# A change to a kernel

A Trainium2 kernel in raw Bass for eight cores. Each change is traced through the code before it is run; then its result is given, and at the end why.

## The inputs

From the reference program:

~~~python
kernel_name = 'mk_prb_d1_jaxref_1024_49d7ec'
~~~

The reference program's inputs, by name, type and shape, before any split over the cores:

~~~text
L0_attn_x: float32 [8, 2048, 1024]
L0_attn_norm_w: float32 [1024]
L0_attn_v_w: float32 [1024, 1024]
L0_attn_v_b: float32 [1024]
L0_attn_mx_w: float32 [3200, 1024]
L0_attn_mx_b: float32 [3200]
L0_attn_h_w: float32 [1024, 1024]
L0_attn_h_b: float32 [1024]
L0_attn_gamma: float32 [2, 128]
L0_attn_beta: float32 [2, 128]
L0_attn_alpha_rb: float32 [1, 128]
L0_attn_beta_rb: float32 [1, 128]
L0_attn_xproj_w: float32 [96, 1024]
L0_attn_dt_w: float32 [1024, 64]
L0_attn_dt_b: float32 [1024]
L0_attn_A_log: float32 [1024, 16]
L0_attn_D_p: float32 [1024]
L0_ffn_gate_w: float32 [1024, 64]
L0_ffn_shared_gate_w: float32 [1024, 1]
L0_ffn_shared_gate_up_w: float32 [1024, 4096]
L0_ffn_shared_down_w: float32 [2048, 1024]
L0_ffn_expert_gate_up_w: float32 [64, 1024, 1024]
L0_ffn_expert_down_w: float32 [64, 512, 1024]
~~~

## The kernel

This version passes the check below. Parts that the changes do not touch are left out, as marked.

~~~python
import numpy as np
import ml_dtypes
import concourse.bass as bass
import concourse.mybir as mybir
from concourse.bass import IndirectOffsetOnAxis
from concourse.bass_utils import run_bass_kernel_spmd
from contextlib import ExitStack
F32 = mybir.dt.float32
BF16 = mybir.dt.bfloat16
U32 = mybir.dt.uint32
AF = mybir.ActivationFunctionType
OP = mybir.AluOpType
AX = mybir.AxisListType
NCORES = 8
B, L, D = 8, 2048, 1024
# ... lines 16 to 18 left out
E = 64
CAP = 512
# ... lines 21 to 25 left out
NO = L // 128
DROP = 65536.0
def _host_arrays(inputs):
# ... lines 29 to 52 left out
    a["xproj_wT"] = asc(np.asarray(inputs["L0_attn_xproj_w"], f32).T)
    a["dt_wT"] = asc(np.asarray(inputs["L0_attn_dt_w"], f32).T)
    a["dt_b"] = asc(np.asarray(inputs["L0_attn_dt_b"], f32).reshape(8, 128).T)
    a["A_log"] = asc(np.asarray(inputs["L0_attn_A_log"], f32).reshape(8, 128, NST)
                     .transpose(1, 0, 2).reshape(128, 8 * NST))
    a["D_p"] = asc(np.asarray(inputs["L0_attn_D_p"], f32).reshape(8, 128).T)
    a["gate_w"] = asc(np.asarray(inputs["L0_ffn_gate_w"], f32).reshape(8, 128, E).transpose(1, 0, 2)).reshape(128, 8 * E)
    a["sg_w"] = asc(np.asarray(inputs["L0_ffn_shared_gate_w"], f32).reshape(8, 128).T)
    a["sgu_w"] = asc(np.asarray(inputs["L0_ffn_shared_gate_up_w"], f32).reshape(8, 128, 2, 16, 128)
                     .transpose(3, 1, 0, 2, 4)).reshape(16 * 128, 8 * 256)
# ... lines 63 to 65 left out
    a["identity"] = np.eye(128, dtype=f32)
    a["identity_bf"] = np.eye(128, dtype=ml_dtypes.bfloat16)
    a["ones_f"] = np.ones((128, 128), f32)
# ... lines 69 to 75 stand in the diff
    ang = np.arange(L, dtype=np.float64)[:, None] * freqs[None, :]
    a["cos2"] = asc(np.concatenate([np.cos(ang).T, np.cos(ang).T], 0).astype(f32))
    a["sin2"] = asc(np.concatenate([-np.sin(ang).T, np.sin(ang).T], 0).astype(f32))
    return a
class Region:
    def __init__(self, tensor, start, words):
        self.t, self.off, self.end = tensor, start, start + words
    def raw(self, words):
        a = self.t[:, self.off:self.off + words]
        self.off += (words + 15) & ~15
        assert self.off <= self.end, (self.off, self.end)
        return a
    def f32(self, *shape):
        a = self.raw(int(np.prod(shape)))
        return a.rearrange("p (a c) -> p a c", a=shape[0]) if len(shape) == 2 else a
    def u32(self, *shape):
        return self.raw(int(np.prod(shape))).bitcast(U32)
    def bf(self, *shape):
        n = int(np.prod(shape))
        a = self.raw((n + 1) // 2).bitcast(BF16)[:, :n]
        return a.rearrange("p (a c) -> p a c", a=shape[0]) if len(shape) == 2 else a
def build_program():
# ... lines 98 to 101 left out
    def S(name):
        if name not in sem_table:
            sem_table[name] = spare.pop(0) if spare else stk.enter_context(nc.semaphore(name))
        return sem_table[name]
    din = {}
    def dram_in(name, shape, dt=F32):
        din[name] = nc.dram_tensor(name, list(shape), dt, kind="ExternalInput").ap()
        return din[name]
    x_own = dram_in("x_own", (L, D))
    for i in range(NCORES):
        dram_in(f"xr{i}", (1024, 2048))
    for nm, shp in [
# ... lines 114 to 117 left out
        ("xproj_wT", (D, 96)), ("dt_wT", (DTR, D)), ("dt_b", (128, 8)),
        ("A_log", (128, 8 * NST)), ("D_p", (128, 8)),
        ("gate_w", (128, 8 * E)), ("sg_w", (128, 8)), ("sgu_w", (16 * 128, 8 * 256)), ("sdown_w", (ISH, D)),
# ... lines 121 to 133 stand in the diff
    xn_own_d = dram_t("xn_own_d", (L, D), BF16)
    xn2T_d = dram_t("xn2T_d", (D, L))
    base_d = dram_t("base_d", (L, D))
    rT_d = dram_t("rT_d", (D, L))
    mxT_d = dram_t("mxT_d", (D, L), BF16)
    v_d = dram_t("v_d", (L, D), BF16)
    gtab_d = dram_t("gtab_d", (E * CAP, 1), U32)
    out_all = dram_t("out_all", (E * CAP, D), BF16)
    BC_d = dram_t("BC_d", (2 * NST, L))
    L_d = dram_t("L_d", (D, L))
    psum = stk.enter_context(nc.psum_tensor("psum", [128, 4096], F32))
    pb = [psum[:, i * 512:(i + 1) * 512] for i in range(8)]
    AR = 50688
    ar = stk.enter_context(nc.sbuf_tensor("ar", [128, AR], F32))
    def small(name, shape, dt=F32):
        return stk.enter_context(nc.sbuf_tensor(name, list(shape), dt))
# ... lines 150 to 158 left out
    c_iota64 = const("iota64_row", (128, 64))
# ... lines 160 to 184 left out
    s_gx = small("s_gx", (128, NO * 8), U32)
# ... lines 186 to 188 left out
    A = Region(ar, 0, AR)
    s_onesf = A.f32(128)
    s_onesb = c_onesb[:, :]
    s_tri = A.bf(128)
    s_before = A.bf(7, 128)
    s_gate = A.f32(8, E)
    s_gwc = A.bf(8, E)
    s_sgw = A.bf(8)
# ... lines 197 to 199 left out
    s_dtin = A.bf(L)
    s_xnT = A.bf(8, L)
    at_x2T = A.off
    s_x2T = A.bf(8, L)
    at_xc = A.off
    s_xc = [A.f32(8, 512) for _ in range(2)]
    at_x2c = A.off
# ... lines 207 to 209 left out
    s_xt = [A.bf(8, 256) for _ in range(4)]
    at_xn = A.off
    s_xn = [A.f32(D) for _ in range(3)]
    s_xn += [Region(ar, at_vw + q * D, D).f32(D) for q in range(4)]
# ... lines 214 to 221 stand in the diff
    s_dg = [A.f32(128) for _ in range(6)]
    s_m8 = A.f32(8, 8)
    s_m8o = A.f32(NO, 8)
    s_ixo = A.u32(NO * 8)
    s_ixf = A.f32(NO * 8)
    s_rep = A.f32(512)
    s_mask = [A.bf(8, E) for _ in range(2)]
    s_masko = A.bf(NO, E)
    s_bse = A.f32(E)
    s_e512 = A.f32(E)
    s_pf = s_rep
    s_V = A.f32(NO, E)
    s_sc = [A.f32(E) for _ in range(2)]
# ... lines 235 to 237 left out
    s_ws = A.f32(NO)
    s_sg = A.f32(NO)
# ... lines 240 to 245 stand in the diff
    s_sdw = o.bf(16, D)
    o = Region(ar, at_x2c, 4096)
    s_wgu = [o.bf(8, 256) for _ in range(4)]
# ... lines 249 to 271 stand in the diff
    turn = {}
    for what, i in SEQ:
        if what in ("XP", "V", "UP", "DN"):
# ... lines 275 to 279 left out
    UPS = [i for what, i in SEQ if what == "UP"]
    UPN = {i: u for u, i in enumerate(UPS)}
    with nc.Block() as block:
# ... lines 283 to 285 left out
        def store_ln(s, i):
            cols = slice(i * 512, (i + 1) * 512)
            s.wait_ge(S("x2_dve"), 8 * (i + 1))
            s.dma_start(out=xn2T_d.rearrange("(h p) t -> p h t", p=128)[:, :, cols], in_=s_x2c).then_inc(S("x2_out"), 16)
# ... lines 290 to 296 left out
            s.wait_ge(S("pair_free"), turn["DN", k] + 1)
            s.dma_start(out=base_d[k * 128:(k + 1) * 128, :], in_=s_bo[k % 2]).then_inc(S(f"bo_out{k % 2}"), 16)
# ... lines 299 to 305 stand in the diff
            for tt, src in consts:
                s.dma_start(out=tt[:, :], in_=src).then_inc(S("const_in"), 16)
            for tt, nm in late:
                s.dma_start(out=tt, in_=din[nm]).then_inc(S("const_in"), 16)
            s.dma_start(out=s_before, in_=din["before"].rearrange("p (b c) -> p b c", b=7)).then_inc(S("const_in"), 16)
            s.dma_start(out=s_gate, in_=din["gate_w"].rearrange("p (h e) -> p h e", h=8)).then_inc(S("const_in"), 16)
            for what, i in SEQ:
                if what == "ST":
                    for k in range(4 * i, 4 * i + 4):
                        if k >= 7:
                            s.wait_ge(S("xn_act"), k - 6)
                        s.dma_start(out=s_xn[k % 7], in_=x_own[k * 128:(k + 1) * 128, :]).then_inc(S(f"x_in{k % 7}"), 16)
                    if i == 0:
                        for q in range(2):
                            for h in range(2):
                                s.dma_start(out=s_xc[q][:, :, h * 256:(h + 1) * 256],
                                            in_=din["xr0"][(2 * q + h) * 128:(2 * q + h + 1) * 128, :].rearrange(
# ... lines 323 to 328 stand in the diff
                    if i >= 2:
                        s.wait_ge(S("pair_free"), turn["DN", i - 2] + 1)
                    s.dma_start(out=s_xb[i % 2], in_=x_own[i * 128:(i + 1) * 128, :]).then_inc(S(f"xb_in{i % 2}"), 16)
                    if i >= 1:
                        store_dn(s, i - 1)
            store_dn(s, NO - 1)
# ... lines 335 to 340 stand in the diff
        def _(g):
            g.dma_start(out=s_xt[0], in_=din["xr0"][0:128, :].rearrange("p (c t) -> p c t", c=8)).then_inc(S("xt_in0"), 16)
            g.dma_start(out=w_xp, in_=din["xproj_wT"].rearrange("(hc p) f -> p hc f", p=128)).then_inc(S("w_in"), 16)
# ... lines 344 to 353 stand in the diff
                if what == "R":
                    while loaded < min(64, 4 * i + 8):
                        if loaded >= 4:
                            g.wait_ge(S("r_pe"), loaded - 3)
                        b, q = divmod(loaded, 8)
                        g.dma_start(out=s_xt[loaded % 4], in_=din[f"xr{b}"][q * 128:(q + 1) * 128, :].rearrange(
                            "p (c t) -> p c t", c=8)).then_inc(S(f"xt_in{loaded % 4}"), 16)
                        loaded += 1
                elif what == "LN" and i == 3:
                    g.wait_ge(S("xn_act"), NO)
                    g.dma_start(out=s_vw, in_=din["v_wT"].rearrange("(c p) d -> p c d", p=128)).then_inc(S("vw_in"), 16)
                elif what == "DT" and i == 0:
                    g.wait_ge(S("x2_out"), 16 * 4)
                    g.wait_ge(S("x2_act"), 4)
# ... lines 368 to 370 left out
                elif what == "UP":
# ... lines 372 to 376 left out
                    u = 16 * hf + f + 3
                    if sd == 1 and 4 <= u < 32:
# ... lines 379 to 393 stand in the diff
            for h in range(8):
                mm = t.matmul(pb[6][:, 0:E], s_onesf, s_gate[:, h, :], start=(h == 0), stop=(h == 7))
            mm.then_inc(S("gm_pe"), 1)
            for what, i in SEQ:
                if what == "ST":
                    if i >= 2:
                        t.wait_ge(S("x2_dve"), 8 * (i - 1))
                    for k in range(4):
                        for m in range(3):
                            n = 12 * i + 3 * k + m
                            t.wait_ge(S("dg_act"), n + 1)
                            t.matmul(pb[3 * (i % 2) + m][:, k * 128:(k + 1) * 128], s_onesf, s_dg[n % 6],
                                     start=True, stop=True).then_inc(S("bc_pe"), 1)
                elif what == "R":
# ... lines 408 to 421 stand in the diff
                        count_pe(t, i - 1)
                elif what == "XP":
                    n = turn[what, i]
                    if i == 0:
                        t.wait_ge(S("w_in"), 16 * 4)
                        t.wait_ge(S("x2_dve"), 32)
                    free_pair(t, n)
                    t.wait_ge(S("x2_act"), i + 1)
# ... lines 430 to 432 left out
                    for h in range(8):
                        mm = t.matmul(b[0:32, :], w_xp[:, h, 64:96], s_x2T[:, h, i * 512:(i + 1) * 512], start=(h == 0), stop=(h == 7))
# ... lines 435 to 443 stand in the diff
                    t.wait_ge(S("xp_act"), i + 1)
                    for q in range(4):
                        n = turn[what, (i, q)]
                        free_pair(t, n)
                        for m in range(2):
                            mm = t.matmul(PAIR[n % 2][m][:, :], w_dt[0:64, 2 * q + m, :], s_dtin[0:64, i * 512:(i + 1) * 512],
                                          start=True, stop=True)
                        mm.then_inc(S("dt_pe"), 1)
                elif what == "V":
# ... lines 453 to 456 left out
                    for d in range(2):
# ... lines 458 to 461 left out
                        mm = t.matmul(out[:, :], s_onesb[0:1, :], w_vb[0:1, d * 512:(d + 1) * 512], start=False, stop=True)
                    mm.then_inc(S("v_pe"), 1)
                elif what == "UP":
# ... lines 465 to 470 left out
                    cols = slice(hf * 1024 + sd * 512, hf * 1024 + (sd + 1) * 512)
                    for m in range(2):
                        for h in range(8):
                            mm = t.matmul(PAIR[n % 2][m][:, :], s_wgu[u % 4][:, h, m * 128:(m + 1) * 128], s_xnT[:, h, cols],
                                          start=(h == 0), stop=(h == 7))
                    mm.then_inc(S("up_pe"), 1)
                elif what == "DN":
# ... lines 478 to 482 left out
                    for d in range(2):
                        for f in range(16):
                            mm = t.matmul(PAIR[n % 2][d][:, :], s_act[:, f, (i % 8) * 128:(i % 8 + 1) * 128],
                                          s_sdw[:, f, d * 512:(d + 1) * 512], start=(f == 0), stop=(f == 15))
# ... lines 487 to 503 stand in the diff
            a.activation(s_expA[:, :], A_log[:, :], AF.Exp)
            for what, i in SEQ:
                if what == "ST":
                    a.wait_ge(S("rr_dve"), i + 1)
                    c4 = slice(4 * i, 4 * i + 4)
                    a.activation(s_rs[:, 0:2 * NO].rearrange("p (a c) -> p a c", a=2)[:, :, c4], s_rr[:, :, c4], AF.Sqrt).then_inc(S("sq_act"), 1)
                    a.wait_ge(S("stat"), i + 1)
                    for k in range(4):
# ... lines 512 to 519 left out
                        a.activation(s_xnb[kt % 2], s_xn[kt % 7], AF.Identity, bias=s_nmr[:, kt:kt + 1],
                                     scale=s_rstd[:, kt:kt + 1]).then_inc(S("xn_act"), 1)
                        a.wait_ge(S("xn_act"), kt + 1)
                        a.dma_start(out=xn_own_d[kt * 128:(kt + 1) * 128, :], in_=s_xnb[kt % 2]).then_inc(S(f"xno_out{kt % 2}"), 16)
                elif what == "LN":
                    cols = slice(i * 512, (i + 1) * 512)
                    a.wait_ge(S("xnT_dve"), i + 1)
                    a.copy(s_xnT[:, :, cols], s_xc[i % 2]).then_inc(S("xnT_act"), 1)
                    a.wait_ge(S("x2_dve"), 8 * (i + 1))
                    a.copy(s_x2T[:, :, cols], s_x2c).then_inc(S("x2_act"), 1)
                elif what == "XP":
# ... lines 531 to 535 left out
                        a.wait_ge(S(f"bc_out{i % 2}"), 16 * (i // 2))
                    a.copy(s_bcs[i % 2][0:32], pbk[0:32, :]).then_inc(S("pair_free"), 1)
                    a.wait_ge(S("pair_free"), n + 1)
# ... lines 539 to 545 stand in the diff
                        a.wait_ge(S("dt_pe"), 4 * i + q + 1)
                        if q == 0 and i >= 2:
                            a.wait_ge(S("L_out"), 16 * (i - 1))
                        for m in range(2):
                            g8 = 2 * q + m
                            op = a.activation(s_xc[i % 2][:, g8, :], PAIR[n % 2][m][:, :], AF.Sigmoid, scale=-1.0,
# ... lines 552 to 558 left out
                elif what == "V":
# ... lines 560 to 568 left out
                    a.wait_ge(S("pair_free"), n + 1)
                    a.dma_start(out=v_d[i * 128:(i + 1) * 128, :], in_=s_vo[i % 2]).then_inc(S(f"v_out{i % 2}"), 16)
                elif what == "UP":
                    n = turn[what, i]
                    u = UPN[i]
                    a.wait_ge(S("up_pe"), u + 1)
                    if u >= 2:
                        a.wait_ge(S("pair_free"), turn["UP", UPS[u - 2]] + 1)
                    a.activation(s_s1[u % 2], PAIR[n % 2][0][:, :], AF.Silu).then_inc(S("up_act"), 1)
                elif what == "DN":
                    a.wait_ge(S(f"xb_in{i % 2}"), 16 * (i // 2 + 1))
                    a.activation(s_xb[i % 2], s_xb[i % 2], AF.Identity, bias=s_nmr[:, i:i + 1],
                                 scale=s_rp1[:, i:i + 1]).then_inc(S("xb_act"), 1)
                elif what == "FW":
# ... lines 583 to 592 left out
        def _(v):
# ... lines 594 to 596 left out
            v.tensor_scalar(s_ndtb[:, :], dt_b[:, :], -1.0, None, OP.mult).then_inc(S("ndtb"), 1)
# ... lines 598 to 601 left out
            v.scalar_tensor_tensor(s_gwc, pb[6][:, 0:E].unsqueeze(1).broadcast_to([128, 8, E]), -1.0 / D, s_gate,
                                   OP.mult, OP.add).then_inc(S("gwc"), 1)
            for what, i in SEQ:
                if what == "ST":
# ... lines 606 to 617 left out
                    v.tensor_scalar(s_tmp[:, c4], var, EPS, None, OP.add).then_inc(chain, 1)
# ... lines 619 to 623 left out
                    v.tensor_tensor(s_tmp[:, c4], var, s_rr[:, 0, c4], OP.mult).then_inc(chain, 1)
                    n += 1
                    v.wait_ge(chain, n)
                    v.tensor_scalar(s_tmp[:, c4], s_tmp[:, c4], EPS, None, OP.add).then_inc(chain, 1)
# ... lines 628 to 631 left out
                    v.tensor_scalar(s_rp1[:, c4], s_rstd[:, c4], 1.0, None, OP.add).then_inc(chain, 1)
                    n += 1
                    v.scalar_tensor_tensor(s_nmr[:, c4], mean, -1.0, s_rstd[:, c4], OP.mult, OP.mult).then_inc(S("stat"), 1)
                elif what == "LN":
# ... lines 636 to 639 left out
                    wide = [pb[bk + m][:, :].unsqueeze(1).broadcast_to([128, 8, 512]) for m in range(2)]
                    v.tensor_tensor(x, x, wide[0], OP.mult).then_inc(chain, 1)
                    n += 1
                    v.wait_ge(chain, n)
                    v.tensor_tensor(x, x, wide[1], OP.add).then_inc(S("xnT_dve"), 1)
                    v.wait_ge(S("xnT_dve"), i + 1)
                    if i:
                        v.wait_ge(S("x2_out"), 16 * i)
                        v.wait_ge(S("x2_act"), i)
                    for h in range(8):
# ... lines 650 to 656 stand in the diff
                    for j in range(8):
                        v.max(m8[:, j, :], pl[:, j * E:(j + 1) * E]).then_inc(chain, 1)
                    n += 8
                    v.wait_ge(chain, n)
                    for j in range(8):
                        v.match_replace(s_rep[:, j * E:(j + 1) * E], m8[:, j, :], pl[:, j * E:(j + 1) * E], -3e38).then_inc(chain, 1)
                        if i < 2:
                            v.max_index(s_ixo[:, (8 * i + j) * 8:(8 * i + j + 1) * 8], m8[:, j, :],
                                        pl[:, j * E:(j + 1) * E]).then_inc(chain, 1)
# ... lines 666 to 669 left out
                    v.tensor_tensor(mask, s_rep.rearrange("p (j e) -> p j e", j=8), pl[:, :].rearrange("p (j e) -> p j e", j=8),
                                    OP.not_equal).then_inc(S("r_mask"), 1)
# ... lines 672 to 676 left out
                elif what == "UP":
# ... lines 678 to 685 left out
                    v.tensor_tensor(s_act[:, f, sd * 512:(sd + 1) * 512], s_s1[u % 2], PAIR[nn % 2][1][:, :],
                                    OP.mult).then_inc(S("pair_free"), 1)
                elif what == "DN":
# ... lines 689 to 691 left out
                    if i == 0:
                        v.wait_ge(S("sg_act"), 1)
                    if i >= 2:
                        v.wait_ge(S(f"bo_out{i % 2}"), 16 * (i // 2))
                    for d in range(2):
                        cols = slice(d * 512, (d + 1) * 512)
                        op = v.scalar_tensor_tensor(s_bo[i % 2][:, cols], PAIR[nn % 2][d][:, :], s_sg[:, i:i + 1],
                                                    s_xb[i % 2][:, cols], OP.mult, OP.add)
                    op.then_inc(S("pair_free"), 1)
                elif what == "FB":
                    v.wait_ge(S("cnt_pe"), 14)
                    v.reduce_sum(s_bse, pb[0][:, :].rearrange("p (j e) -> p e j", j=8), AX.X).then_inc(S("base_dve"), 1)
                    v.tensor_copy(s_ixf, s_ixo).then_inc(chain, 1)
# ... lines 705 to 726 stand in the diff
                        q = 8 * i + j
                        if j >= 2:
                            v.wait_ge(chain, n - 1)
                        v.scalar_tensor_tensor(s_sc[j % 2], c_iota64[:, :], s_ixf[:, q:q + 1], s_V[:, i, :],
                                               OP.is_equal, OP.mult, accum_out=s_slot[:, q:q + 1]).then_inc(chain, 1)
                        n += 1
                    v.wait_ge(chain, n)
                    v.tensor_copy(s_gx[:, 8 * i:8 * i + 8], s_slot[:, 8 * i:8 * i + 8]).then_inc(S("gx"), 1)
                elif what == "FW":
                    v.scalar_tensor_tensor(s_nb, s_m8o[:, :, 0], -1.0, s_rstd, OP.mult, OP.mult).then_inc(S("nb_dve"), 1)
# ... lines 737 to 740 left out
                    v.tensor_tensor(s_e8, s_e8, s_ws.unsqueeze(2).broadcast_to([128, NO, 8]), OP.mult).then_inc(chain, 1)
                    n += 1
                    v.wait_ge(chain, n)
                    v.scalar_tensor_tensor(s_w8[:, :], s_slot, DROP, s_e8.rearrange("p k j -> p (k j)"),
                                           OP.is_lt, OP.mult).then_inc(chain, 1)
                    n += 1
    A = Region(ar, 0, AR)
# ... lines 748 to 769 left out
    GU = [(pb[0], pb[1]), (pb[2], pb[3])]
    TB = [pb[4], pb[7]]
    EO = [pb[5], pb[6]]
# ... lines 773 to 777 left out
    with nc.Block() as block:
# ... lines 779 to 795 left out
        def gather(g, last, ex):
            if ex >= 2:
                g.wait_ge(S("et_pe"), 4 * (ex - 1))
            for sb in range(4):
                gc = ex * 4 + sb
                g.indirect_dma_start(s_braw[ex % 2][:, sb, :], None, xn_own_d, IndirectOffsetOnAxis(s_gtT[:, gc:gc + 1], 0),
                                     bounds_check=last, oob_is_err=False).then_inc(S(f"braw_in{ex % 2}"), 16)
        def rows_T(t, r):
# ... lines 804 to 808 left out
            for h in range(8):
                mm = t.transpose(TB[r % 2][:, h * 64:(h + 1) * 64].bitcast(BF16),
                                 s_braw[ex % 2][:, sb, h * 128:(h + 1) * 128], c_identb[:, :])
            mm.then_inc(S("et_pe"), 1)
# ... lines 813 to 837 left out
        def gated(v, r):
# ... lines 839 to 843 left out
            v.tensor_tensor(s_eact[ex % 2][:, ic, :], s_es1[r % 2], GU[r % 2][1][:, :], OP.mult).then_inc(S("es_dve"), 1)
# ... lines 845 to 866 left out
        def _(g):
            last = g.to_reg(L - 1)
# ... lines 869 to 884 left out
        def _(t):
            for half in range(2):
# ... lines 887 to 889 left out
                t.transpose(pb[4][:, 0:128], s_gtraw.bitcast(F32), c_ident[:, :]).then_inc(S("gt_pe"), 1)
# ... lines 891 to 893 left out
            for r in range(NU + 4):
                ex, ic = divmod(r, 4)
                if r < NU:
# ... lines 897 to 901 left out
                    for m in range(2):
                        for h in range(8):
                            mm = t.matmul(GU[r % 2][m][:, :], s_wg[ex % 2][:, h, m * 512 + ic * 128:m * 512 + (ic + 1) * 128],
                                          s_bufT[ex % 2][:, h, :], start=(h == 0), stop=(h == 7))
                        mm.then_inc(S("eg_pe"), 1)
                if r >= 4:
# ... lines 908 to 911 left out
                    for d in range(2):
                        if q:
                            t.wait_ge(S("eo_act"), 2 * q - 1 + d)
                        for i in range(4):
                            mm = t.matmul(EO[d][:, :], s_eact[e % 2][:, i, ic * 128:(ic + 1) * 128],
                                          s_wd[e % 2][:, i, d * 512:(d + 1) * 512], start=(i == 0), stop=(i == 3))
                        mm.then_inc(S("ed_pe"), 1)
# ... lines 919 to 956 left out
        def _(v):
            for half in range(2):
                v.wait_ge(S("gt_pe"), half + 1)
                v.tensor_copy(s_gtT[:, half * 128:(half + 1) * 128].bitcast(F32), pb[4][:, 0:128]).then_inc(S("gt_sb"), 1)
            for r in range(NU):
                ph, c2, nn, g, col = scan_step(r)
                st = r // 4
                if nn == 0:
# ... lines 965 to 970 left out
                    v.tensor_scalar(s_ya[:, g, :], s_du[:, g, :], D_p[:, g8:g8 + 1], None, OP.mult).then_inc(S("scan_du"), 1)
                    v.scalar_tensor_tensor(s_du[:, g, :], s_L[:, g, :], -1.0, s_du[:, g, :],
                                           OP.mult, OP.mult).then_inc(S("scan_du"), 1)
# ... lines 974 to 977 left out
                v.tensor_tensor(s_xB, s_du[:, g, :], s_bB[st % 2], OP.mult).then_inc(S("scan_xB"), 1)
# ... lines 979 to 983 left out
                v.tensor_tensor_scan(s_hh, s_dA[r % 4], s_xB, init, OP.mult, OP.add).then_inc(S("scan_h"), 1)
# ... lines 985 to 987 left out
                v.tensor_tensor(s_hy, s_hh, s_bC[st % 2], OP.mult).then_inc(S("scan_hy"), 1)
# ... lines 989 to 993 left out
                v.tensor_tensor(s_ya[:, g, :], s_ya[:, g, :], s_hy, OP.add).then_inc(S("scan_ya"), 1)
            gated(v, NU - 1)
    A = Region(ar, 0, AR)
# ... lines 997 to 1043 left out
    SB = psum[:, 0:2048]
    PU, PH, PC, PT = pb[4], pb[5], pb[6], pb[7]
# ... lines 1046 to 1050 left out
    for G in range(5):
# ... lines 1052 to 1060 left out
    with nc.Block() as block:
        def load_g(s, G):
            s.dma_start(out=s_mxT[0], in_=mxT_d.rearrange("(g p) t -> p g t", p=128)[
                :, :, G * 512:(G + 1) * 512]).then_inc(S("mxg_in"), 16)
# ... lines 1065 to 1069 left out
        def _(s):
# ... lines 1071 to 1077 left out
            for cc in range(4):
                if cc:
                    s.wait_ge(S("rot"), 4 * cc)
                s.dma_start(out=s_csn, in_=din["cos2"][:, cc * 512:(cc + 1) * 512]).then_inc(S("cs_in"), 16)
                s.dma_start(out=s_sn2, in_=din["sin2"][:, cc * 512:(cc + 1) * 512]).then_inc(S("cs_in"), 16)
# ... lines 1083 to 1121 left out
        def _(g):
# ... lines 1123 to 1128 left out
            last = g.to_reg(E * CAP - 1)
# ... lines 1130 to 1133 left out
            for k in range(NO):
                for m in range(2):
# ... lines 1136 to 1138 left out
                    for j in range(4):
                        g.indirect_dma_start(s_crow[q % 3][:, j, :], None, out_all,
                                             IndirectOffsetOnAxis(s_gx[:, 8 * k + 4 * m + j:8 * k + 4 * m + j + 1], 0),
                                             bounds_check=last, oob_is_err=False).then_inc(S(f"crow_in{q % 3}"), 16)
        @block.tensor
        def _(t):
            for q in range(NP1):
# ... lines 1146 to 1154 left out
                for h in range(8):
                    w = w_z[:, h, :] if fb == 0 else w_r[:, h, (fb - 1) * 128:fb * 128]
                    mm = t.matmul(pb[q % 4][:, :], w, s_mxT[tc % 2][:, h, :], start=(h == 0), stop=(h == 7))
                mm.then_inc(S("p1_pe"), 1)
            for what, i in ORDER:
                if what == "SC":
# ... lines 1161 to 1170 left out
                    for lo in range(0, (i + 1) * 128, 512):
                        hi = min(lo + 512, (i + 1) * 128)
# ... lines 1173 to 1175 left out
                        mm = t.matmul(SB[:, lo:hi], s_aT[:, qc], s_bT[:, lo:hi], start=False, stop=True)
                    mm.then_inc(S("sc_pe"), 1)
                elif what == "TR":
                    t.wait_ge(S("pbf"), i + 1)
                    for b in range(TBN[i + 1] - TBN[i]):
# ... lines 1181 to 1183 left out
                        for kb in range(8 * b, min(8 * b + 8, i + 1)):
                            mm = t.transpose(PT[:, (kb % 8) * 64:(kb % 8 + 1) * 64].bitcast(BF16),
                                             s_pbf[:, kb * 128:(kb + 1) * 128], c_identb[:, :])
                        mm.then_inc(S("at_pe"), 1)
                elif what == "AV":
# ... lines 1189 to 1191 left out
                    for d in range(8):
# ... lines 1193 to 1195 left out
                        for kb in range(nk):
                            q0 = max(0, kb - 4 * i) * 128
                            mm = t.matmul(pb[d % 4][:, q0:512], s_vv[:, kb, d * 128:(d + 1) * 128], s_at[:, kb, q0:512],
                                          start=(kb == 0), stop=(kb == nk - 1))
                        mm.then_inc(S("av_pe"), 1)
                elif what == "UH":
                    G, b = divmod(i, 4)
                    if b == 0:
                        t.wait_ge(S("mxg_in"), 16 * (G + 1))
                        t.wait_ge(S("hro"), 8 * (G + 1))
# ... lines 1206 to 1209 left out
                    for d in range(2):
# ... lines 1211 to 1232 left out
                        for j in range(8):
                            mm = t.matmul(PC[:, :], s_wdg[:, j, :], s_crow[(2 * i + j // 4) % 3][:, j % 4, cols],
                                          start=(j == 0), stop=(j == 7))
                        mm.then_inc(S("cmb_pe"), 1)
        @block.scalar
        def _(a):
            for q in range(NP1):
                tc, fb = divmod(q, 9)
                a.wait_ge(S("p1_pe"), q + 1)
                if fb == 0:
                    if tc:
                        a.wait_ge(S("qk"), 2 * tc)
                    a.activation(s_z1, pb[q % 4][:, :], AF.Silu, bias=mx_b[:, 8:9]).then_inc(S("p1_act"), 1)
# ... lines 1246 to 1365 left out
def kernel(**inputs):
# ... lines 1367 to 1376 left out
    for c in range(NCORES):
# ... lines 1378 to 1381 left out
        before = np.zeros((128, 7, 128), ml_dtypes.bfloat16)
# ... lines 1383 to 1389 left out
~~~

## The check

Each version is built for the chip and then run in the instruction-level simulator with its race detector on. The run must end, and the outputs must be finite and agree with the reference within bounds. A version can fail by a data race, a semaphore race, a deadlock, NaN or inf, wrong values, a read of memory that it has not written, or a refusal by the build. The simulator fills memory that was never written with NaN and refuses most reads of bytes that still belong to an earlier tile. The race detector takes semaphore waits and drains, with what follows from them, as order. Queue order serves between TensorE's matmuls and transposes, except in the row-tile case below; on another engine it does not order a compute instruction's write after an earlier compute instruction's read, whatever the distance. It also counts as data races, when nothing orders them, two engines on one PSUM bank and 32-partition quadrant, reads included; two matmuls from different row tiles of one tiling mode into one bank and quadrant; and two Pool instructions in which different Q7 cores both read or both write the same 16 partitions, the cores being counted from each operand's start partition. A wait on an engine's compute instruction covers its earlier compute instructions. Most reads of SBUF or PSUM bytes last written under another tensor's name are refused, padding included.

## Change 1, to the kernel above

~~~diff
--- before.py
+++ after.py
@@ -69,7 +69,7 @@
     a["ones_bf"] = np.ones((128, 128), ml_dtypes.bfloat16)
     a["tri_excl_bf"] = np.triu(np.ones((128, 128), f32), 1).astype(ml_dtypes.bfloat16)
     a["diagmask_bf"] = np.triu(np.full((128, 128), -1e30, f32), 1).astype(ml_dtypes.bfloat16)
-    a["tokid"] = (np.arange(NO)[None, :] * 128 + np.arange(128)[:, None]).astype(np.uint32)
+    a["row1"] = np.arange(1, 129, dtype=f32).reshape(128, 1)
     a["iota64_row"] = np.broadcast_to(np.arange(64, dtype=f32), (128, 64)).copy()
     half = ZDIM // 2
     freqs = np.exp(np.arange(half, dtype=np.float64) * (-np.log(10000.0) / half))
@@ -121,13 +121,12 @@
         ("egu_w", (E, D, 2 * IEXP)), ("edown_w", (E, IEXP, D)),
         ("identity", (128, 128)), ("ones_f", (128, 128)),
         ("iota64_row", (128, 64)), ("mxb_row", (1, MXF)), ("hb_row", (1, D)),
-        ("cos2", (128, L)), ("sin2", (128, L)), ("cpool", (128, 8)),
+        ("cos2", (128, L)), ("sin2", (128, L)), ("cpool", (128, 8)), ("row1", (128, 1)),
     ]:
         dram_in(nm, shp)
     for nm, shp in [("tri_excl_bf", (128, 128)), ("ones_bf", (128, 128)), ("identity_bf", (128, 128)), ("diagmask_bf", (128, 128)),
                     ("before", (128, 7 * 128))]:
         dram_in(nm, shp, BF16)
-    dram_in("tokid", (128, NO), U32)
     y_out = nc.dram_tensor("y", [L, D], F32, kind="ExternalOutput").ap()
     def dram_t(name, shape, dt=F32):
         return nc.dram_tensor(name, list(shape), dt).ap()
@@ -214,8 +213,7 @@
     s_xnb = [A.bf(D) for _ in range(2)]
     s_bn = [A.f32(2, 6) for _ in range(2)]
     s_mv = A.f32(NO, 2)
-    s_tok = A.u32(NO)
-    s_none = A.u32(E * CAP // 128)
+    s_row1 = A.f32(1)
     s_rr = A.f32(2, NO)
     s_tmp = A.f32(NO)
     at_dg = A.off
@@ -240,6 +238,13 @@
     s_bcs = [A.f32(512) for _ in range(2)]
     s_vo = [a.bitcast(BF16) for a in s_bcs]
     s_s1 = [Region(ar, at_dg, 512).f32(512), s_gate.rearrange("p h e -> p (h e)")]
+    o = Region(ar, at_xn, 3072)
+    s_oh = []
+    for _ in range(2):
+        s_oh.append((o.bf(32, 16), o.bf(32, 32), o.bf(32, 32), o.bf(32, 16)))
+    s_tab = Region(ar, at_xn + 256, 1024).f32(1024)
+    o = Region(ar, at_x2c, 4096)
+    s_hi, s_lo, s_rnd = [o.f32(NO, E) for _ in range(3)]
     o = Region(ar, at_xc, 8192)
     s_act = o.bf(16, 1024)
     o = Region(ar, at_x2T, 8192)
@@ -249,23 +254,23 @@
     o = Region(ar, at_vw, 4096)
     s_xb = [o.f32(D) for _ in range(2)]
     s_bo = [o.f32(D) for _ in range(2)]
-    late = [(s_onesf, "ones_f"), (s_tri, "tri_excl_bf"), (s_tok, "tokid")]
+    late = [(s_onesf, "ones_f"), (s_tri, "tri_excl_bf"), (s_row1, "row1")]
     NC = len(consts) + len(late) + 2
     SEQ = []
     SEQ += [("ST", 0), ("ST", 1), ("LN", 0), ("R", 0), ("ST", 2), ("LN", 1), ("R", 1), ("ST", 3), ("LN", 2), ("LN", 3)]
-    SEQ += [("XP", tc) for tc in range(4)] + [("G", 0)]
+    SEQ += [("P", 0)] + [("XP", tc) for tc in range(4)] + [("G", 0)]
     main = []
     for tc in range(4):
         main += [("DT", tc)] + [("V", 4 * tc + i) for i in range(4)]
     for hf in range(2):
         main += [("UP", (hf, f, s)) for f in range(16) for s in range(2)]
         main += [("DN", 8 * hf + k) for k in range(8)]
-    side = [("R", g) for g in range(2, 16)] + [("FB", 0)] + [("F", k) for k in range(NO)] + [("FW", 0)]
-    due = [3 * (g + 1) for g in range(14)] + [44] + [46 + k for k in range(NO)] + [64]
+    side = [(3 * (g + 1), ("R", g + 2)) for g in range(14)] + [(44, ("FB", 0))] + [(46 + k, ("F", k)) for k in range(NO)]
+    side += [(1 + n, ("T", divmod(n, NO))) for n in range(2 * NO)] + [(64, ("FW", 0))]
+    side.sort(key=lambda d: d[0])
     for i, m in enumerate(main):
-        while side and due[0] <= i:
-            SEQ.append(side.pop(0))
-            due.pop(0)
+        while side and side[0][0] <= i:
+            SEQ.append(side.pop(0)[1])
         SEQ.append(m)
     assert not side
     PAIR = [(pb[1], pb[2]), (pb[3], pb[4])]
@@ -299,7 +304,7 @@
         def count_pe(t, i):
             t.wait_ge(S("r_mask"), i + 1)
             if i == 2:
-                t.wait_ge(S("x2_dve"), 32)
+                t.wait_ge(S("sg_act"), 1)
             t.matmul(pb[0][:, :], s_before[:, i // 2 - 1, :], s_mask[i % 2], start=(i == 2), stop=(i == 15)).then_inc(S("cnt_pe"), 1)
         @block.sync
         def _(s):
@@ -323,6 +328,13 @@
                                                 "p (c t) -> p c t", c=8)).then_inc(S(f"xc_in{q}"), 16)
                 elif what == "LN":
                     store_ln(s, i)
+                elif what == "T" and i[1] == NO - 1:
+                    h = i[0]
+                    s.wait_ge(S("tab_dve"), h + 1)
+                    for e in range(8):
+                        s.dma_start(out=gtab_d.rearrange("(g e p i) x -> e p g (i x)", g=8, e=8, p=16)[e][:, 4 * h:4 * h + 4, :],
+                                    in_=s_tab.bitcast(U32).rearrange("p (g c) -> p g c", g=4)[
+                                        e * 16:(e + 1) * 16, :, e * 32:(e + 1) * 32]).then_inc(S("tab_out"), 16)
                 elif what == "DN":
                     if i == 0:
                         s.wait_ge(S("v_pe"), NO)
@@ -335,6 +347,7 @@
             for p in range(2):
                 s.wait_ge(S(f"bo_out{p}"), 16 * 8)
             s.wait_ge(S("x2_out"), 16 * 4)
+            s.wait_ge(S("tab_out"), 16 * 16)
             for p in range(2):
                 s.wait_ge(S(f"xno_out{p}"), 16 * 8)
         @block.gpsimd
@@ -344,10 +357,6 @@
             g.dma_start(out=w_dt[0:64], in_=din["dt_wT"].rearrange("r (c f) -> r c f", c=8)).then_inc(S("w_in"), 16)
             g.dma_start(out=s_sgw, in_=din["sg_w"]).then_inc(S("w_in"), 16)
             g.dma_start(out=w_vb[0:1], in_=din["v_b"]).then_inc(S("w_in"), 16)
-            last = g.to_reg(E * CAP - 1)
-            g.memset(s_none, L).then_inc(S("none_set"), 1)
-            g.wait_ge(S("none_set"), 1)
-            g.dma_start(out=gtab_d.rearrange("(p i) x -> p (i x)", p=128), in_=s_none).then_inc(S("none_out"), 16)
             g.wait_ge(S("const_in"), 16 * NC)
             loaded = 1
             for n, (what, i) in enumerate(SEQ):
@@ -379,15 +388,6 @@
                         g.wait_ge(S("up_pe"), 2 * (u - 3))
                         g.dma_start(out=s_wgu[u % 4], in_=din["sgu_w"][(u % 16) * 128:(u % 16 + 1) * 128, :].rearrange(
                             "p (c f) -> p c f", c=8)).then_inc(S(f"wgu_in{u % 4}"), 16)
-                elif what == "F":
-                    g.wait_ge(S("gx"), i + 1)
-                    if i == 0:
-                        g.wait_ge(S("none_out"), 16)
-                    for j in range(8):
-                        g.indirect_dma_start(gtab_d, IndirectOffsetOnAxis(s_gx[:, 8 * i + j:8 * i + j + 1], 0),
-                                             s_tok[:, i:i + 1], None, bounds_check=last,
-                                             oob_is_err=False).then_inc(S("gtab_out"), 16)
-            g.wait_ge(S("gtab_out"), 128 * NO)
         @block.tensor
         def _(t):
             t.wait_ge(S("const_in"), 16 * NC)
@@ -408,14 +408,16 @@
                     if i < 2:
                         t.wait_ge(S("gwc"), 1)
                     else:
-                        t.wait_ge(S("r_mask"), i - 1)
+                        t.wait_ge(S("r_mask"), i)
+                    if i == 1:
+                        t.wait_ge(S("r_mask"), 1)
                     for q in range(4):
                         c = 4 * i + q
                         t.wait_ge(S(f"xt_in{c % 4}"), 16 * (c // 4 + 1))
                         for sub in range(2):
                             j = 2 * q + sub
                             for h in range(8):
-                                mm = t.matmul(pb[6 + i % 2][:, j * E:(j + 1) * E], s_xt[c % 4][:, h, sub * 128:(sub + 1) * 128],
+                                mm = t.matmul(pb[7][:, j * E:(j + 1) * E], s_xt[c % 4][:, h, sub * 128:(sub + 1) * 128],
                                               s_gwc[:, h, :], start=(h == 0), stop=(h == 7))
                         mm.then_inc(S("r_pe"), 1)
                     if i >= 3:
@@ -435,9 +437,10 @@
                     mm.then_inc(S("xp_pe"), 1)
                 elif what == "G":
                     t.wait_ge(S("xnT_act"), 4)
+                    t.wait_ge(S("x2_dve"), 32)
                     for k in range(NO):
                         for h in range(8):
-                            mm = t.matmul(pb[5][:, k:k + 1], s_xnT[:, h, k * 128:(k + 1) * 128], s_sgw[:, h:h + 1],
+                            mm = t.matmul(pb[0][:, k:k + 1], s_xnT[:, h, k * 128:(k + 1) * 128], s_sgw[:, h:h + 1],
                                           start=(h == 0), stop=(h == 7))
                     mm.then_inc(S("g_pe"), 1)
                 elif what == "DT":
@@ -487,17 +490,32 @@
                     mm.then_inc(S("dn_pe"), 1)
                 elif what == "FB":
                     count_pe(t, 15)
+                elif what == "P":
+                    t.wait_ge(S("r_mask"), 2)
+                    t.wait_ge(S("x2_dve"), 32)
                     for k in range(NO):
-                        if k == 0:
-                            t.wait_ge(S("sg_act"), 1)
-                        if k == 8:
-                            t.wait_ge(S("base_dve"), 1)
-                        out = pb[5 if k < 8 else 0][:, (k % 8) * E:(k % 8 + 1) * E]
+                        out = pb[5 + k // 8][:, (k % 8) * E:(k % 8 + 1) * E]
                         mm = t.matmul(out, s_tri, s_masko[:, k, :], start=True, stop=(k == 0))
                         for j in range(k):
                             mm = t.matmul(out, s_onesb, s_masko[:, j, :], start=False, stop=(j == k - 1))
                         if k % 8 == 7:
                             mm.then_inc(S("pos_pe"), 1)
+                elif what == "T":
+                    h, k = i
+                    n = NO * h + k
+                    hi, lo, lov, hik = s_oh[n % 2]
+                    t.wait_ge(S("oh_dve"), n + 1)
+                    if h and k == 0:
+                        t.wait_ge(S("tab_dve"), h)
+                    for g in range(4):
+                        out = psum[:, 2560 + g * 256:2560 + (g + 1) * 256]
+                        e8 = slice(8 * g, 8 * g + 8)
+                        mm = t.matmul(out, hi[:, e8, :].rearrange("p e c -> p (e c)"), lov[:, e8, :].rearrange("p e c -> p (e c)"),
+                                      start=(k == 0), stop=False)
+                        if k:
+                            mm = t.matmul(out, hik[:, e8, :].rearrange("p e c -> p (e c)"),
+                                          lo[:, e8, :].rearrange("p e c -> p (e c)"), start=False, stop=(k == NO - 1))
+                    mm.then_inc(S("tab_pe"), 1)
         @block.scalar
         def _(a):
             a.wait_ge(S("const_in"), 16 * NC)
@@ -539,7 +557,7 @@
                     a.dma_start(out=BC_d[:, i * 512:(i + 1) * 512], in_=s_bcs[i % 2][0:32]).then_inc(S(f"bc_out{i % 2}"), 16)
                 elif what == "G":
                     a.wait_ge(S("g_pe"), 1)
-                    a.activation(s_sg, pb[5][:, 0:NO], AF.Sigmoid).then_inc(S("sg_act"), 1)
+                    a.activation(s_sg, pb[0][:, 0:NO], AF.Sigmoid).then_inc(S("sg_act"), 1)
                 elif what == "DT":
                     for q in range(4):
                         n = turn[what, (i, q)]
@@ -650,7 +668,7 @@
                         v.scalar_tensor_tensor(s_x2c[:, h, :], x[:, h, :], norm_w[:, h:h + 1], pb[bk + 2][:, :],
                                                OP.mult, OP.mult).then_inc(S("x2_dve"), 1)
                 elif what == "R":
-                    pl = pb[6 + i % 2]
+                    pl = pb[7]
                     m8 = s_m8 if i >= 2 else s_m8o[:, 8 * i:8 * i + 8, :]
                     mask = s_mask[i % 2] if i >= 2 else s_masko[:, 8 * i:8 * i + 8, :]
                     v.wait_ge(S("r_pe"), 4 * (i + 1))
@@ -705,22 +723,74 @@
                     n += 1
                     v.wait_ge(S("base_dve"), 1)
                     for b in range(2):
-                        pos = pb[5 if b == 0 else 0][:, :].rearrange("p (j e) -> p j e", j=8)
                         pf = s_pf.rearrange("p (j e) -> p j e", j=8)
                         V = s_V[:, 8 * b:8 * b + 8, :]
-                        v.wait_ge(S("pos_pe"), b + 1)
                         v.wait_ge(chain, n)
-                        v.tensor_tensor(pf, pos, s_bse.unsqueeze(1).broadcast_to([128, 8, E]), OP.add).then_inc(chain, 1)
+                        v.tensor_tensor(pf, V, s_bse.unsqueeze(1).broadcast_to([128, 8, E]), OP.add).then_inc(chain, 1)
                         n += 1
                         v.wait_ge(chain, n)
                         v.tensor_scalar(pf, pf, float(CAP), DROP, OP.is_ge, OP.mult).then_inc(chain, 1)
                         n += 1
                         v.wait_ge(chain, n)
-                        v.tensor_tensor(pf, pf, pos, OP.add).then_inc(chain, 1)
+                        v.tensor_tensor(V, pf, V, OP.add).then_inc(chain, 1)
                         n += 1
                         v.wait_ge(chain, n)
-                        v.tensor_tensor(V, pf, s_e512.unsqueeze(1).broadcast_to([128, 8, E]), OP.add).then_inc(chain, 1)
+                        v.tensor_tensor(V, V, s_e512.unsqueeze(1).broadcast_to([128, 8, E]), OP.add).then_inc(chain, 1)
                         n += 1
+                elif what == "P":
+                    for b in range(2):
+                        v.wait_ge(S("pos_pe"), b + 1)
+                        v.tensor_copy(s_V[:, 8 * b:8 * b + 8, :], pb[5 + b].rearrange("p (j e) -> p j e", j=8)).then_inc(chain, 1)
+                    n += 2
+                    v.wait_ge(S("x2_out"), 16 * 4)
+                    v.wait_ge(S("x2_act"), 4)
+                    v.wait_ge(chain, n)
+                    v.tensor_scalar(s_rnd, s_V, -15.5, 1.0 / 32.0, OP.add, OP.mult).then_inc(chain, 1)
+                    n += 1
+                    v.wait_ge(chain, n)
+                    v.tensor_scalar(s_rnd, s_rnd, 8388608.0, None, OP.add).then_inc(chain, 1)
+                    n += 1
+                    v.wait_ge(chain, n)
+                    v.tensor_scalar(s_hi, s_rnd, -8388608.0, None, OP.add).then_inc(chain, 1)
+                    n += 1
+                    v.wait_ge(chain, n)
+                    v.scalar_tensor_tensor(s_lo, s_hi, -32.0, s_V, OP.mult, OP.add).then_inc(chain, 1)
+                    n += 1
+                    v.tensor_scalar(s_rnd, s_masko, -100.0, 100.0, OP.mult, OP.add).then_inc(chain, 1)
+                    n += 1
+                    v.wait_ge(chain, n)
+                    v.tensor_tensor(s_hi, s_hi, s_rnd, OP.add).then_inc(S("pos_dve"), 1)
+                    v.wait_ge(S("pos_dve"), 1)
+                    v.wait_ge(S("xn_act"), NO)
+                elif what == "T":
+                    h, k = i
+                    q = NO * h + k
+                    hi, lo, lov, hik = s_oh[q % 2]
+                    e32 = slice(32 * h, 32 * h + 32)
+                    if q >= 2:
+                        v.wait_ge(S("tab_pe"), q - 1)
+                    if h and k == 0:
+                        v.wait_ge(S("tab_out"), 16 * 8)
+                    v.tensor_tensor(hi, s_hi[:, k, e32].unsqueeze(2).broadcast_to([128, 32, 16]),
+                                    c_iota64[:, 0:16].unsqueeze(1).broadcast_to([128, 32, 16]), OP.is_equal).then_inc(chain, 1)
+                    v.tensor_tensor(lo, s_lo[:, k, e32].unsqueeze(2).broadcast_to([128, 32, 32]),
+                                    c_iota64[:, 0:32].unsqueeze(1).broadcast_to([128, 32, 32]), OP.is_equal).then_inc(chain, 1)
+                    n += 2
+                    v.wait_ge(chain, n)
+                    v.tensor_scalar(hik, hi, 128.0 * k, None, OP.mult).then_inc(chain, 1)
+                    n += 1
+                    v.wait_ge(chain, n)
+                    v.tensor_scalar(lov, lo, s_row1[:, 0:1], None, OP.mult).then_inc(S("oh_dve"), 1)
+                    if k == NO - 1:
+                        tb = psum[:, 2560:3584]
+                        v.wait_ge(S("tab_pe"), q + 1)
+                        v.tensor_scalar(s_tab, tb, 0.0, float(L + 1), OP.is_equal, OP.mult).then_inc(chain, 1)
+                        n += 1
+                        v.wait_ge(chain, n)
+                        v.scalar_tensor_tensor(s_tab, tb, -1.0, s_tab, OP.add, OP.add).then_inc(chain, 1)
+                        n += 1
+                        v.wait_ge(chain, n)
+                        v.tensor_copy(s_tab.bitcast(U32), s_tab).then_inc(S("tab_dve"), 1)
                 elif what == "F":
                     v.wait_ge(chain, n)
                     for j in range(8):
~~~

### Trace

1. Hunks in order.
   - Host: `tokid` is replaced by `row1` (1..128, fp32); DRAM inputs follow.
   - SBUF: `s_tok`, `s_none` go; `s_row1` arrives.
   - Overlays: `s_oh` and `s_tab` at `at_xn`; `s_hi, s_lo, s_rnd` at `at_x2c`.
   - SEQ: `("P", 0)` before the XPs; 32 `T` entries due at 1..32; `late` changed.
   - `count_pe`: waits `sg_act`.
   - Sync: eight table stores per half, `tab_out`, and a final wait of 256.
   - Pool: the `gtab_d` fill and the indirect scatter are removed.
   - Tensor: R uses only `pb[7]`; G moves to `pb[0]`; P uses `pb[5]`, `pb[6]`; T accumulates in `psum[:, 2560:3584]`.
   - Scalar: G reads `pb[0]`.
   - Vector: FB works on `s_V`; P computes hi and lo; T builds one-hots and evacuates the table.

2. Shapes and constants. `late` still has three entries, so NC and `const_in` are unchanged. `s_oh` takes 256+512+512+256 = 1536 words, two sets 3072, which equals the Region. `hi` gives 8*16 = 128 stationary columns, and `lov` 8*32 = 256 moving columns, so each output is [128, 256]. The store view has i = 32768/(8*8*16) = 32, so both sides are [16, 4, 32]. The values 128*k ≤ 1920 and row ≤ 128 are exact in bf16. These close.

3. R on one bank. R 0 waits `gwc`, R 1 waits `r_mask` 1, and R 2 waits `r_mask` 2. At R 15 it waits `r_mask` 15, the increment of R 14. The printed reads of `pl` precede that increment, and a wait on it covers earlier VectorE instructions. Lines 672 to 676 are left out. On the printed lines this closes.

4. G and the counts on bank 0. G waits `x2_dve` 32, after the last LN readers of banks 0 to 5. ACT reads `pb[0][:, 0:NO]` and raises `sg_act`; the first count matmul (i == 2) waits `sg_act` 1. FB's `reduce_sum` waits `cnt_pe` 14. Closed.

5. `at_xn`. ACT reads `s_xn` until `xn_act` 16, and P ends with `v.wait_ge(S("xn_act"), NO)` before any one-hot is written. `s_tab` covers words 256..1279, which are `lo` and `lov` of set 0. At T(0,15) the table write waits `tab_pe` 16, past every matmul of that half. At T(1,0) the one-hot write waits `tab_out` 128, all eight stores. PE waits `tab_dve` 1 before restarting banks 5 and 6. Closed by those three waits.

6. `at_x2c`. Is the area free while `s_hi` and `s_lo` live? The added Region gives words 0..1023 to `s_hi`, 1024..2047 to `s_lo`, 2048..3071 to `s_rnd`. The unchanged line `o = Region(ar, at_x2c, 4096)` / `s_wgu = [o.bf(8, 256) for _ in range(4)]` gives 2048 bf16 = 1024 words per slot. So `s_wgu[0]` is exactly `s_hi`, `s_wgu[1]` is `s_lo`, and `s_wgu[2]` is `s_rnd`.

7. When are both used? `main` holds 4 DT plus 16 V before the first UP, so UP (0,0,0) is main item 20. T n is due at 1+n, so T 0..19 come before item 20 and T 20..31 after it. T(1,4) up to T(1,15) therefore read `s_hi[:, k, e32]` and `s_lo[:, k, e32]` after the first UP must already have its weights in `s_wgu[0]`. The lifetimes overlap by the schedule alone.

8. What orders the weight DMA? On Pool, at `DT` 0 the printed waits are `x2_out` 64 and `x2_act` 4; lines 368 to 370 are left out. The printed UP path loads only from u = 4 on, so slots 0 to 3 are first filled earlier. P on VectorE waits the same `x2_out` 64 and `x2_act` 4 before writing `s_rnd`, `s_hi`, `s_lo`. The new `pos_dve` is awaited only by VectorE itself. The unchanged hidden lines cannot name `pos_dve`, and no wait there could cover T 20..31 without holding back UP 0, which PE issues before the matmuls of T 20.

9. Could a later semaphore order the refills? For u = 4 the load waits `up_pe` 2, so slot 0 is refilled after UP 1, around main item 22. T 21 onward on VectorE still reads `s_hi` then. At 2, `up_pe` says nothing of these reads of VectorE's. The DMA write and the VectorE reads of the same words are unordered: a data race in SBUF that does not depend on timing.

10. PSUM bits in T. `start=(k == 0)` is set for g = 0 and for g = 1, which are the two halves of bank 5 (2560..2815 and 2816..3071); g = 2, 3 share bank 6. The Trainium skill's PSUM page states that a `first_mm` matmul clears the written bits of the whole bank over its quadrants. So at k = 0, g = 1 clears the bits of g = 0. At k = 1, g = 0 runs with `start=False` on clear bits and overwrites. Tokens 0..127 vanish from half of the expert groups, with finite values.

11. Rounding in P. `(V - 15.5)/32 + 8388608.0` in fp32: for V = 0 this is 8388607.515625. Below 2^23 the fp32 spacing is 0.5, so the result is 8388607.5 and `s_hi` becomes -0.5. For V = 7, -0.265625 also rounds to -0.5; V = 8 gives 0. Slots 0 to 7 of every expert match no hi code, and their table words become L. This is a second wrong-value fault.

12. FB and the table. Formerly the slot was local position + DROP flag + `s_e512`; the new lines `V = pf + V`, then `+ s_e512`, give the same. Entries dropped by the global count now stay in the table, but `s_slot < DROP` removes them in the combine. Closed.

13. Final stores. `tab_out` reaches 16*16 = 256 for two halves of eight DMAs, and sync's last wait is 256. T(1,0) on VectorE waits stores of half 0, issued at T(0,15) in sync's order; no new cycle appears.

14. Ranking. Steps 10 and 11 give wrong numbers visible only in the final comparison. Steps 6 to 9 give an unordered DMA write over `s_hi` and `s_lo`, met by the race detector as the weights load. The earliest expected failure is the data race, from the double use of `at_x2c`.

Verdict before the run: it fails with a data race (chance of passing: 2 in 100).

### Result

The version failed with a data race.

~~~text
RaceCondition: Single-core race (core 0)
WRITE(ar) without proper synchronization with prior op WRITE(ar) which is DVE instruction #175, but this WRITE is only synchronized with DVE instructions through #171. The current op is SDMA packets on SWDGE queue 0 (qPoolDynamic) engines 0,1,2,3,4,5,6,7,8,9,10,11,12,13,14,15 (#19 on engine 0).
Prior Instruction I-5153 : DVE TensorScalarPtr out=[dt.float32@ar_set+30480:[[50688, 128], [1, 1024]]] in=[dt.float32@ar_set+30480:[[50688, 128], [1, 1024]], 8388608] op0=AluOpType.add reverse0=False op1=AluOpType.bypass reverse1=False apply_transpose=False is_tensor_scalar_addr=False is_scalar_tensor_tensor=False is_tensor_tensor_scan=False negate_second_output=False  update:S[dve_chain]++1
Current Instruction I-233 :  PL DMACopy out=[dt.bfloat16@ar_set+60960:[[101376, 128], [1, 2048]]] in=[dt.float32@sgu_w_set+524288:[[2048, 128], [1, 2048]]] queue=qPoolDynamic mode=Copy oob_is_err=True cce_op=AluOpType.bypass single_packet=False ant_dge_precooked=False  update:S[wgu_in2]+=16
~~~

## Trying a fix

Steps 6 to 8: `s_rnd` (word 30480, VectorE #175) and `s_wgu[2]` (bf16 element 60960) coincide; Pool's load waited only through #171. The repair needs a Pool wait on `pos_dve` and lasting codes elsewhere: bf16 in `s_xnb`. Steps 10 and 11 are mended too.

~~~diff
--- before.py
+++ after.py
@@ -245,5 +245,6 @@
     s_tab = Region(ar, at_xn + 256, 1024).f32(1024)
     o = Region(ar, at_x2c, 4096)
-    s_hi, s_lo, s_rnd = [o.f32(NO, E) for _ in range(3)]
+    s_hif, s_rnd = [o.f32(NO, E) for _ in range(2)]
+    s_hi, s_lo = [a.rearrange("p (k e) -> p k e", k=NO) for a in s_xnb]
     o = Region(ar, at_xc, 8192)
     s_act = o.bf(16, 1024)
@@ -375,4 +376,5 @@
                     g.wait_ge(S("x2_out"), 16 * 4)
                     g.wait_ge(S("x2_act"), 4)
+                    g.wait_ge(S("pos_dve"), 1)
                     for u in range(4):
                         g.dma_start(out=s_wgu[u], in_=din["sgu_w"][u * 128:(u + 1) * 128, :].rearrange(
@@ -512,5 +514,5 @@
                         e8 = slice(8 * g, 8 * g + 8)
                         mm = t.matmul(out, hi[:, e8, :].rearrange("p e c -> p (e c)"), lov[:, e8, :].rearrange("p e c -> p (e c)"),
-                                      start=(k == 0), stop=False)
+                                      start=(k == 0 and g % 2 == 0), stop=False)
                         if k:
                             mm = t.matmul(out, hik[:, e8, :].rearrange("p e c -> p (e c)"),
@@ -745,20 +747,22 @@
                     v.wait_ge(S("x2_out"), 16 * 4)
                     v.wait_ge(S("x2_act"), 4)
+                    for p in range(2):
+                        v.wait_ge(S(f"xno_out{p}"), 16 * 8)
                     v.wait_ge(chain, n)
                     v.tensor_scalar(s_rnd, s_V, -15.5, 1.0 / 32.0, OP.add, OP.mult).then_inc(chain, 1)
                     n += 1
                     v.wait_ge(chain, n)
-                    v.tensor_scalar(s_rnd, s_rnd, 8388608.0, None, OP.add).then_inc(chain, 1)
-                    n += 1
-                    v.wait_ge(chain, n)
-                    v.tensor_scalar(s_hi, s_rnd, -8388608.0, None, OP.add).then_inc(chain, 1)
-                    n += 1
-                    v.wait_ge(chain, n)
-                    v.scalar_tensor_tensor(s_lo, s_hi, -32.0, s_V, OP.mult, OP.add).then_inc(chain, 1)
+                    v.tensor_scalar(s_rnd, s_rnd, 12582912.0, None, OP.add).then_inc(chain, 1)
+                    n += 1
+                    v.wait_ge(chain, n)
+                    v.tensor_scalar(s_hif, s_rnd, -12582912.0, None, OP.add).then_inc(chain, 1)
+                    n += 1
+                    v.wait_ge(chain, n)
+                    v.scalar_tensor_tensor(s_lo, s_hif, -32.0, s_V, OP.mult, OP.add).then_inc(chain, 1)
                     n += 1
                     v.tensor_scalar(s_rnd, s_masko, -100.0, 100.0, OP.mult, OP.add).then_inc(chain, 1)
                     n += 1
                     v.wait_ge(chain, n)
-                    v.tensor_tensor(s_hi, s_hi, s_rnd, OP.add).then_inc(S("pos_dve"), 1)
+                    v.tensor_tensor(s_hi, s_hif, s_rnd, OP.add).then_inc(S("pos_dve"), 1)
                     v.wait_ge(S("pos_dve"), 1)
                     v.wait_ge(S("xn_act"), NO)
~~~

After `pos_dve` nothing reads the scratch at `at_x2c`, so the weight loads are ordered. `s_xnb` is free once both `xno_out` counts reach 128, and codes up to 163 and 0 to 31 are exact in bf16. One start per bank keeps both halves, and the larger constant rounds to whole numbers. The risks are VectorE comparing bf16 with fp32 inputs, and left-out lines that use `s_xnb` or reread the logits in `pb[7]`. Chance of passing: 77 in 100.

The patched version stopped with an error in the simulator.

~~~text
RuntimeError: I-1756: start=False matmul into psum outside an open accumulation group in that PSUM bank (none started, already stopped, or the data belongs to another group): missing start=True?
~~~

### A second try, on top of the first

The first cause held and its race is gone; the patch for step 10 fell short. The message names a `start=False` matmul outside an open accumulation group of its PSUM bank, without naming the bank. With `start` given only for even `g`, `g` 0 and 1 share one group in bank 5, and `g` 2 and 3 one in bank 6. The `hik` matmul still has `stop=(k == NO - 1)` for every `g`. At `k` 15, `g` 0 therefore closes bank 5's group after its second matmul, and `g` 1 issues `lov` with `start=False` into a stopped group. Bank 6 would meet the same at `g` 3. The group must stay open until its last matmul, the `hik` of the odd `g`; a second start would clear the first half's bits again.

~~~diff
--- before.py
+++ after.py
@@ -517,5 +517,6 @@
                         if k:
                             mm = t.matmul(out, hik[:, e8, :].rearrange("p e c -> p (e c)"),
-                                          lo[:, e8, :].rearrange("p e c -> p (e c)"), start=False, stop=(k == NO - 1))
+                                          lo[:, e8, :].rearrange("p e c -> p (e c)"), start=False,
+                                          stop=(k == NO - 1 and g % 2 == 1))
                     mm.then_inc(S("tab_pe"), 1)
         @block.scalar
~~~

Each bank now has one start, at `k` 0 of its even `g`, and one stop, at `k` 15 of its odd `g`, in both halves. VectorE reads the banks only after `tab_pe` of that last step, so both groups are closed by then. Numbers are unchanged. What remains is whatever the stop hid: the table stores, the second half, the later blocks and the final comparison. Chance of passing: 83 in 100.

The patched version passed the check.

The pass confirms the combination: ordered weight loads, codes in `s_xnb`, one start and one stop per bank, and values within bounds; it was not run on a chip. No run tested the wait, the move, the `start` or the constant alone. The patch cures the faults and keeps the table by matmul. It gives up the freedom of Pool's first `s_wgu` loads to run beside P, and P waits for both `xno_out` counts.

## Why change 1 failed

By the check's rule only semaphore waits and drains, with what follows from them, order these two engines. Before the change, `x2_out` 64 and `x2_act` 4 covered the last readers of `s_x2c`, so Pool's first loads were safe; P writes after those same events.

The second run showed a rule of the simulator: a matmul with `start=False`, issued as this kernel issues it, needs an open accumulation group in its PSUM bank. Two column ranges that share a bank's one start also share its group, so only the last matmul of the odd `g` may stop it. The Trainium skill's PSUM page states that the flag of a group's last matmul has no observable effect on the chip, so the second try's edit only satisfies the simulator; the moved `start` is what keeps the values.

A chip could be harmed by the missing wait too: weights and rounding data can overwrite each other.

The trace in hindsight. The forecast of a data race was right. Step 6 decided it with the overlay map, and step 8 found that Pool does not wait for P.

Step 14 named another pair than the one reported: "an unordered DMA write over `s_hi` and `s_lo`". The message shows the load of `s_wgu[2]` against P's write of `s_rnd`. The T reads of steps 7 and 9 are real hazards of the same overlay but are not what was reported. Step 8 rested partly on left-out lines for the first loads; the message confirms the lack of order.

The faults of steps 10 and 11 recount correctly, but no run shows their wrong values. Step 14's "visible only in the final comparison" is unsupported for step 10: the later message also names data that "belongs to another group", so the simulator may stop at that fault before any comparison. The patched version mends both: one start per bank for the bits, and 12582912.0, where the fp32 spacing is 1 on both sides, for the rounding. The first try's forecast missed that sharing a start also means sharing a stop.

To carry over. When a change lays new scratch over an SBUF region that already has a later tenant, check that the waits of that tenant's first load cover the new writer and last reader, not only the old one. When column ranges of one PSUM bank are merged into one accumulation group, keep the start on the group's first matmul in the bank and the stop on its last.
